# Attention phase: group loops written out in Python, the row-maximum turn as an F32R matmul against a rounded identity, and the first P·V block of each half-head issued later

A Trainium2 kernel in raw Bass, reviewed for correctness before it was run.

## The reference

~~~python
import numpy as np
import jax
import jax.numpy as jnp
def _softmax(x, axis=-1):
    return jax.nn.softmax(x, axis=axis)
def _gelu(x):
    return jax.nn.gelu(x, approximate=True)
def _silu(x):
    return jax.nn.silu(x)
def _sigmoid(x):
    return jax.nn.sigmoid(x)
def _layernorm(x, axis=-1, eps=1e-05):
    m = jnp.mean(x, axis=axis, keepdims=True)
    v = jnp.var(x, axis=axis, keepdims=True)
    return (x - m) / jnp.sqrt(v + eps)
def _scatter_add(tgt, idx, src, axis=0):
    return tgt.at[idx].add(src)
def _segment_sum(src, seg, n):
    return jax.ops.segment_sum(src, seg, n)
kernel_name = 'mk_prb_d1_jaxref_r4_5b9f2b'
def setup_inputs(seed: int=0):
    np.random.seed(seed)
    _w = jnp.asarray
    def _L0_attn_setup():
        import jax, jax.numpy as jnp
        import numpy as np
        HIDDEN = 256
        HEADS = 16
        HEAD_DIM = HIDDEN // HEADS
        SCALE = HEAD_DIM ** (-0.5)
        key = jax.random.key(seed)
        ks = jax.random.split(key, 9)
        init = 1.0 / np.sqrt(HIDDEN)
        hidden_states = jax.random.normal(ks[0], (8, 256, HIDDEN), dtype=jnp.float32)
        def lin(k):
            kw, kb = jax.random.split(k)
            W = jax.random.uniform(kw, (HIDDEN, HIDDEN), jnp.float32, -init, init)
            b = jax.random.uniform(kb, (HIDDEN,), jnp.float32, -init, init)
            return (W, b)
        Wq, bq = lin(ks[1])
        Wk, bk = lin(ks[2])
        Wv, bv = lin(ks[3])
        Wo, bo = lin(ks[4])
        return {'hidden_states': hidden_states, 'Wq': Wq, 'bq': bq, 'Wk': Wk, 'bk': bk, 'Wv': Wv, 'bv': bv, 'Wo': Wo, 'bo': bo}
    _L0_attn_in = _L0_attn_setup()
    def _L0_ffn_setup():
        import jax, jax.numpy as jnp
        import numpy as np
        import math
        GOLDEN_CENTER = 1.0 / math.e
        GOLDEN_LOWER = 0.5 - math.log(4.0 / 3.0)
        GOLDEN_UPPER = 0.5
        B, T, D = (4, 512, 256)
        E = 8
        I = 1024 // (E // 2)
        def _routing_weights(x, Wr, temperature):
            inh = jax.nn.sigmoid(x @ Wr / temperature)
            in_zone = (inh >= GOLDEN_LOWER) & (inh <= GOLDEN_UPPER)
            dist = jnp.abs(inh - GOLDEN_CENTER)
            w = jnp.exp(-dist / 0.1) * in_zone.astype(x.dtype)
            wsum = w.sum(axis=-1, keepdims=True)
            no_expert = wsum < 1e-08
            fb = jnp.exp(-dist / 0.3)
            _, top2 = jax.lax.top_k(fb, 2)
            fb_mask = jax.nn.one_hot(top2, E, dtype=x.dtype).sum(axis=-2)
            fb_w = fb * fb_mask
            fb_w = fb_w / jnp.clip(fb_w.sum(axis=-1, keepdims=True), 1e-08)
            w = jnp.where(no_expert, fb_w, w)
            wsum = w.sum(axis=-1, keepdims=True)
            return w / jnp.clip(wsum, 1e-08)
        key = jax.random.key(seed)
        k = jax.random.split(key, 6)
        s_d = 1.0 / math.sqrt(D)
        s_i = 1.0 / math.sqrt(I)
        return {'x': jax.random.normal(k[0], (B, T, D), jnp.float32), 'Wg': jax.random.normal(k[1], (E, D, I), jnp.float32) * s_d, 'Wu': jax.random.normal(k[2], (E, D, I), jnp.float32) * s_d, 'Wd': jax.random.normal(k[3], (E, I, D), jnp.float32) * s_i, 'Wr': jax.random.normal(k[4], (D, E), jnp.float32) * s_d, 'temperature': jnp.ones((1,), jnp.float32)}
    _L0_ffn_in = _L0_ffn_setup()
    _d = {'L0_attn_hidden_states': _L0_attn_in['hidden_states'], 'L0_attn_Wq': _L0_attn_in['Wq'], 'L0_attn_bq': _L0_attn_in['bq'], 'L0_attn_Wk': _L0_attn_in['Wk'], 'L0_attn_bk': _L0_attn_in['bk'], 'L0_attn_Wv': _L0_attn_in['Wv'], 'L0_attn_bv': _L0_attn_in['bv'], 'L0_attn_Wo': _L0_attn_in['Wo'], 'L0_attn_bo': _L0_attn_in['bo'], 'L0_ffn_Wg': _L0_ffn_in['Wg'], 'L0_ffn_Wu': _L0_ffn_in['Wu'], 'L0_ffn_Wd': _L0_ffn_in['Wd'], 'L0_ffn_Wr': _L0_ffn_in['Wr'], 'L0_ffn_temperature': _L0_ffn_in['temperature']}
    _x0 = _d['L0_attn_hidden_states']
    _d['L0_attn_hidden_states'] = jax.random.normal(jax.random.fold_in(jax.random.key(seed), 1), (2, 4096, 256), dtype=_x0.dtype)
    del _x0
    return _d
def reference(L0_attn_hidden_states, L0_attn_Wq, L0_attn_bq, L0_attn_Wk, L0_attn_bk, L0_attn_Wv, L0_attn_bv, L0_attn_Wo, L0_attn_bo, L0_ffn_Wg, L0_ffn_Wu, L0_ffn_Wd, L0_ffn_Wr, L0_ffn_temperature):
    def _L0_attn_ref(hidden_states, Wq, bq, Wk, bk, Wv, bv, Wo, bo):
        import jax, jax.numpy as jnp
        import numpy as np
        HIDDEN = 256
        HEADS = 16
        HEAD_DIM = HIDDEN // HEADS
        SCALE = HEAD_DIM ** (-0.5)
        b, s, d = hidden_states.shape
        q = (hidden_states @ Wq.T + bq).reshape(b, s, HEADS, HEAD_DIM)
        k = (hidden_states @ Wk.T + bk).reshape(b, s, HEADS, HEAD_DIM)
        v = (hidden_states @ Wv.T + bv).reshape(b, s, HEADS, HEAD_DIM)
        q = q * SCALE
        scores = jnp.einsum('bqhd,bkhd->bhqk', q, k)
        probs = jax.nn.softmax(scores.astype(jnp.float32), axis=-1).astype(scores.dtype)
        out = jnp.einsum('bhqk,bkhd->bqhd', probs, v).reshape(b, s, d)
        return out @ Wo.T + bo
    def _L0_ffn_ref(x, Wg, Wu, Wd, Wr, temperature):
        import jax, jax.numpy as jnp
        import numpy as np
        import math
        GOLDEN_CENTER = 1.0 / math.e
        GOLDEN_LOWER = 0.5 - math.log(4.0 / 3.0)
        GOLDEN_UPPER = 0.5
        B, T, D = (4, 512, 256)
        E = 8
        I = 1024 // (E // 2)
        def _routing_weights(x, Wr, temperature):
            inh = jax.nn.sigmoid(x @ Wr / temperature)
            in_zone = (inh >= GOLDEN_LOWER) & (inh <= GOLDEN_UPPER)
            dist = jnp.abs(inh - GOLDEN_CENTER)
            w = jnp.exp(-dist / 0.1) * in_zone.astype(x.dtype)
            wsum = w.sum(axis=-1, keepdims=True)
            no_expert = wsum < 1e-08
            fb = jnp.exp(-dist / 0.3)
            _, top2 = jax.lax.top_k(fb, 2)
            fb_mask = jax.nn.one_hot(top2, E, dtype=x.dtype).sum(axis=-2)
            fb_w = fb * fb_mask
            fb_w = fb_w / jnp.clip(fb_w.sum(axis=-1, keepdims=True), 1e-08)
            w = jnp.where(no_expert, fb_w, w)
            wsum = w.sum(axis=-1, keepdims=True)
            return w / jnp.clip(wsum, 1e-08)
        weights = _routing_weights(x, Wr, temperature)
        gate = jnp.einsum('btd,edi->beti', x, Wg)
        up = jnp.einsum('btd,edi->beti', x, Wu)
        h = jax.nn.silu(gate) * up
        e_out = jnp.einsum('beti,eid->betd', h, Wd)
        out = jnp.einsum('bte,betd->btd', weights, e_out)
        return out
    x = L0_attn_hidden_states
    xn = _layernorm(x, axis=-1)
    x = x + _L0_attn_ref(xn, L0_attn_Wq, L0_attn_bq, L0_attn_Wk, L0_attn_bk, L0_attn_Wv, L0_attn_bv, L0_attn_Wo, L0_attn_bo) + _L0_ffn_ref(xn, L0_ffn_Wg, L0_ffn_Wu, L0_ffn_Wd, L0_ffn_Wr, L0_ffn_temperature)
    return x
_drawn_inputs = setup_inputs
def setup_inputs(seed=0):
    import zlib
    import numpy as np
    out = dict(_drawn_inputs(seed))
    spreads = {}
    factors = {'L0_attn_Wq': 8.0,
     'L0_attn_bq': 8.0,
     'L0_attn_Wk': 8.0,
     'L0_attn_bk': 64.0,
     'L0_attn_Wv': 6.714,
     'L0_attn_bv': 2.761,
     'L0_attn_bo': 3.59}
    for name, (base, spread) in spreads.items():
        noise = np.random.default_rng([zlib.crc32(name.encode()), seed]).standard_normal(out[name].shape)
        drawn = base * np.exp(spread * noise) if base else spread * noise
        out[name] = jnp.asarray(drawn.astype(out[name].dtype))
    for name, factor in factors.items():
        out[name] = (out[name] * factor).astype(out[name].dtype)
    return out
~~~

## The kernel before

This version passed the check below.

Parts that the change does not touch are left out, as marked.

~~~python
import concourse.bass as bass
from concourse import mybir
from contextlib import ExitStack
F32 = mybir.dt.float32
BF16 = mybir.dt.bfloat16
F32R = mybir.dt.float32r
ALU = mybir.AluOpType
ACT = mybir.ActivationFunctionType
AX = mybir.AxisListType
P = 128
B, S, D = 2, 4096, 256
H, HD = 16, 16
E, FI = 8, 256
TOK = B * S
KC = D // P
GT = 512
NG = TOK // GT
GPB = S // GT
TPG = GT // P
NT = TOK // P
HEADS = B * H
KB = S // P
QH = S // 2
QSUB = QH // GT
QT = QH // P
MAXW = 1024
MAXU = S // MAXW
UNITS = QT * MAXU
AHEAD = 16
SUPERS = 2 * B * H
TERMS = 3 * HD
ROWSM = TERMS + 2
VC = 32
PRING = 16
STB = 3
SLOTS = KB * QSUB + 1
ROWS_AT = 26
DIVIDE_AT = 14
SCALE = HD ** -0.5
EPS = 1e-5
CENTER, LOWER, UPPER = 0.36787944117144233, 0.5 - 0.28768207245178085, 0.5
TINY = 1e-8
DMA = 16
def tools(nc, ctx):
    def sb(name, shape, dt):
        return ctx.enter_context(nc.sbuf_tensor(name, shape, dt))
    def pb(name, shape, dt):
        return ctx.enter_context(nc.psum_tensor(name, shape, dt))
    def sem(name):
        return ctx.enter_context(nc.semaphore(name))
    return sb, pb, sem
def wait_alone(engine, sem, value, passed):
    engine.wait_ge(sem, value)
    engine.sem_inc(passed, 1)
def product(nc, out, lhs, rhs, low_low=False):
    terms = [(a, b) for k in range(len(lhs)) for a, b in ((0, 0), (0, 1), (1, 0)) + (((1, 1),) if low_low else ())]
    terms = [(k, a, b) for k in range(len(lhs)) for a, b in terms[:len(terms) // len(lhs)]]
# ... lines 58 to 60 left out
def setup_phase(nc, a, c):
    with ExitStack() as ctx:
# ... lines 63 to 80 left out
        def _(sp):
            for n, name in enumerate(("Wq", "Wk", "Wv", "Wo")):
                sp.dma_start(wnat[:, n, :, :], a[name].rearrange("(c p) i -> p c i", p=P)).then_inc(s_w, DMA)
            sp.dma_start(bq[:, :], a["bq"].rearrange("(c p) -> p c", p=P), allow_slow_non_contiguous=True).then_inc(s_small, DMA)
            sp.dma_start(c.bk[:, :], a["bk"].rearrange("(c p) -> p c", p=P), allow_slow_non_contiguous=True).then_inc(s_small, DMA)
            sp.dma_start(c.bv[:, :], a["bv"].partition_broadcast(P)).then_inc(s_small, DMA)
            sp.dma_start(c.bo[:, :], a["bo"].partition_broadcast(P)).then_inc(s_small, DMA)
# ... lines 88 to 91 left out
        @block.gpsimd
        def _(pool):
            nc.gpsimd.memset(c.ident[:, :], 0.0).then_inc(s_zero, 1)
            nc.gpsimd.memset(c.before[:, :, :], 1.0).then_inc(s_zero, 1)
            pool.wait_ge(s_zero, 2)
            nc.gpsimd.affine_select(out=c.ident[:, :], in_=c.ident[:, :], compare_op=ALU.not_equal, fill=1.0,
                                    base=0, pattern=[[-1, P]], channel_multiplier=1).then_inc(s_id, 1)
            nc.gpsimd.affine_select(out=c.before[:, :, :], in_=c.before[:, :, :], compare_op=ALU.is_gt, fill=0.0,
                                    base=0, pattern=[[1, E], [-1, E]], channel_multiplier=0).then_inc(s_id, 1)
            pool.wait_ge(s_ehigh, 3 * 2)
            nc.gpsimd.tensor_tensor(c.experts[1][:, 2, E - 2:, :, :], raw[2][:, E - 2:, :, :], c.experts[0][:, 2, E - 2:, :, :], ALU.subtract).then_inc(s_id, 1)
        @block.tensor
        def _(pe):
            pe.wait_ge(s_id, 1)
            pe.wait_ge(s_w, 4 * DMA)
            for n in range(4):
                for i in range(KC):
                    u = KC * n + i
                    if u >= 2:
                        pe.wait_ge(s_low, u - 1)
                    for o in range(KC):
                        last = nc.tensor.transpose(psT[u % 2][:, o * P:(o + 1) * P], wnat[:, n, o, i * P:(i + 1) * P], c.ident[:, :])
                    last.then_inc(s_t, 1)
        @block.scalar
        def _(act):
            for u in range(4 * KC):
                act.wait_ge(s_t, u + 1)
                nc.scalar.activation(c.wT[u // KC][0][:, u % KC, :], psT[u % 2][:, 0:D], ACT.Identity,
                                     scale=SCALE if u < KC else 1.0).then_inc(s_high, 1)
            for n in range(3):
                act.wait_ge(s_raw[n], DMA)
                for e0 in (0, E // 2):
                    nc.scalar.activation(c.experts[0][:, n, e0:e0 + E // 2, :, :], raw[n][:, e0:e0 + E // 2, :, :], ACT.Identity).then_inc(s_ehigh, 1)
        @block.vector
        def _(dve):
# ... lines 127 to 146 left out
MISC = (("x", 0), ("x", 1), ("route", 0), ("q", 0), ("q", 1), ("k", 0), ("k", 1), ("v", 0), ("v", 1))
MISC_AFTER = {1: (0, 1), 2: (2,), 3: (3, 4), 5: (5, 6), 7: (7, 8)}
SPLITS = 2 * KC
LINKS = 25
def token_phase(nc, a, c):
    with ExitStack() as ctx:
# ... lines 153 to 197 left out
        block = ctx.enter_context(nc.Block())
        def rolled(engine, before, body):
            before()
            with engine.Fori(0, NG // 2 - 1) as gg:
# ... lines 202 to 208 left out
        def _(sp):
# ... lines 210 to 222 left out
            def before():
# ... lines 224 to 230 left out
                store_v(0)
            def body(g, par, last, more):
                if more:
                    sp.wait_ge(xn_done, g + 1)
# ... lines 235 to 250 left out
        @block.tensor
        def _(pe):
            def misc_unit(g, par, n, first):
                kind, i = MISC[n]
                if n >= 2 or not first:
                    pe.wait_ge(misc_free, g * len(MISC) + n - 1)
                bank = misc[(par * len(MISC) + n) % 2]
                if kind == "x":
                    pe.wait_ge(xn_done, g + 1)
                    for t in range(TPG):
                        last = nc.tensor.transpose(bank[:, t * P:(t + 1) * P], xn[:, t, i * P:(i + 1) * P], c.ident[:, :])
                elif kind == "route":
                    pe.wait_ge(misc_free, g * len(MISC) + KC)
                    for t in range(TPG):
                        last = product(nc, bank[:, t * E:(t + 1) * E], tile_of(xT[par], t), pieces(c.wr), low_low=True)
# ... lines 266 to 273 left out
            def gate_up(g, par, e):
                for half in range(KC):
                    pe.wait_ge(hid_ready, (g * E + e) * KC + half + 1)
                    for w, bank in ((0, gate[half]), (1, up[half])):
                        last = product(nc, bank[:, :], expert(w, e, half * P, P), pieces(xT[par]))
                    last.then_inc(gu_full, 1)
            def down_proj(g, e):
                idx = g * E + e
                pe.wait_ge(hl_ready, idx * KC + KC + 2)
                for hf in range(2):
                    pe.wait_ge(down_used, idx * 2 + hf + 1)
                    for j in range(2):
                        t = 2 * hf + j
                        last = product(nc, down[hf][:, j, :], tile_of(hid[e % 2], t), expert(2, e, 0, D))
                    last.then_inc(down_full, 1)
            def before():
                for n in range(len(MISC)):
                    misc_unit(0, 0, n, True)
            def body(g, par, last, more):
                for e in range(E):
                    gate_up(g, par, e)
# ... lines 295 to 301 left out
        @block.scalar
        def _(act):
            def root(g):
                act.wait_ge(stats_done, g + 1)
                nc.scalar.activation(std[:, :], mv[:, :, 1], ACT.Sqrt, bias=c.eps[:, 0:1]).then_inc(std_done, 1)
            def misc_unit(g, par, n):
                kind, i = MISC[n]
                if kind == "route":
                    act.wait_ge(misc_free, g * len(MISC) + n + 1)
                    nc.scalar.activation(rt[:, 1, :, :], rt[:, 0, :, :], ACT.Exp, scale=-1.0).then_inc(exp_given, 1)
                    act.wait_ge(dist_ready, g + 1)
                    nc.scalar.activation(rt[:, 6, :, :], rt[:, 5, :, :], ACT.Exp, scale=-1.0 / 0.1).then_inc(exp_given, 1)
                    nc.scalar.activation(rt[:, 7, :, :], rt[:, 5, :, :], ACT.Exp, scale=-1.0 / 0.3).then_inc(exp_given, 1)
                    return
                if kind == "v":
                    return
                act.wait_ge(misc_full, g * len(MISC) + n + 1)
                bank = misc[(par * len(MISC) + n) % 2]
                if kind == "x":
                    nc.scalar.activation(xT[par][0][:, i, :], bank[:, :], ACT.Identity).then_inc(xh_ready, 1)
                    return
                u = (0 if kind == "q" else KC) + i
                bias = c.bqs if kind == "q" else c.bk
                act.wait_ge(parts_stored[u % 2], (g * (SPLITS // 2) + u // 2 + 1) * DMA)
                nc.scalar.activation(part[u % 2][:, 0, :], bank[:, :], ACT.Identity, bias=bias[:, i:i + 1]).then_inc(high_given, 1)
            def before():
                root(0)
                for n in range(len(MISC)):
                    misc_unit(0, 0, n)
            def body(g, par, last, more):
                for e in range(E):
                    for half in range(KC):
                        act.wait_ge(gu_full, (g * E + e) * KC + half + 1)
                        nc.scalar.activation(gated[half][:, :], gate[half][:, :], ACT.Silu).then_inc(silu_done, 1)
                    for half in range(KC):
                        act.wait_ge(hid_ready, (g * E + e) * KC + half + 1 + 2)
                        nc.scalar.activation(hid[e % 2][0][:, half, :], hraw[half][:, :], ACT.Identity).then_inc(hh_ready, 1)
                    if not last:
                        if e == 0:
# ... lines 341 to 344 left out
        @block.gpsimd
        def _(pool):
            def base_start(g, par):
                pool.wait_ge(x_loaded[par], (g // 2 + 1) * DMA)
                pool.wait_ge(base_stored[par], (g // 2 + 1) * DMA)
                for t in range(TPG):
                    ins = nc.gpsimd.tensor_tensor(base[par][:, t, :], x_in[par][:, t, :], c.bo[:, :], ALU.add)
                ins.then_inc(base_init, 1)
            def before():
                pool.sem_inc(hl_ready, 2)
                base_start(0, 0)
            def body(g, par, last, more):
                for e in range(E):
                    for half in range(KC):
                        pool.wait_ge(hh_ready, (g * E + e) * KC + half + 1)
                        nc.gpsimd.tensor_tensor(hid[e % 2][1][:, half, :], hraw[half][:, :], hid[e % 2][0][:, half, :],
                                                ALU.subtract).then_inc(hl_ready, 1)
# ... lines 362 to 365 left out
        def _(dve):
# ... lines 367 to 433 left out
            def misc_unit(g, par, n):
                kind, i = MISC[n]
                if kind == "x":
                    dve.wait_ge(xh_ready, g * KC + i + 1)
                    nc.vector.tensor_tensor(xT[par][1][:, i, :], misc[(par * len(MISC) + n) % 2][:, :], xT[par][0][:, i, :],
                                            ALU.subtract).then_inc(misc_free, 1)
                elif kind == "route":
                    w, rtotal, over, link, count = route(g, par, n)
                    link(nc.vector.reciprocal(rs[:, 0, :], rtotal))
                    link(nc.vector.tensor_tensor(wts[par][:, :, :], w, over(rs[:, 0, :]), ALU.mult))
                    assert count[0] == LINKS, count
                elif kind in ("q", "k"):
                    u = (0 if kind == "q" else KC) + i
                    bias = c.bqs if kind == "q" else c.bk
                    dve.wait_ge(high_given, g * SPLITS + u + 1)
                    nc.vector.scalar_tensor_tensor(out=part[u % 2][:, 1, :], in0=misc[(par * len(MISC) + n) % 2][:, :], scalar=bias[:, i:i + 1],
                                                   in1=part[u % 2][:, 0, :].bitcast(F32), op0=ALU.add, op1=ALU.subtract).then_inc(misc_free, 1)
                elif kind == "v":
                    dve.wait_ge(misc_full, g * len(MISC) + n + 1)
                    bank = misc[(par * len(MISC) + n) % 2]
# ... lines 454 to 456 left out
            def add_expert(g, par, e):
                idx = g * E + e
                dve.wait_ge(down_used, idx * 2 + 2)
                if e == 0:
                    dve.wait_ge(base_init, g + 1)
                for hf in range(2):
                    dve.wait_ge(down_full, idx * 2 + hf + 1)
                    for j in range(2):
                        t = 2 * hf + j
                        ins = nc.vector.scalar_tensor_tensor(out=base[par][:, t, :], in0=down[hf][:, j, :], scalar=wts[par][:, t, e:e + 1],
                                                             in1=base[par][:, t, :], op0=ALU.mult, op1=ALU.add)
                    ins.then_inc(down_used, 1)
            def before():
                dve.sem_inc(hid_ready, 2)
                dve.sem_inc(down_used, 2)
                norm(0, 0, True)
                for n in range(len(MISC)):
                    misc_unit(0, 0, n)
            def body(g, par, last, more):
                for e in range(E):
                    for half in range(KC):
# ... lines 478 to 482 left out
                    if not last:
                        if e == 0:
                            norm(g + 1, 1 - par, False)
                        for n in MISC_AFTER.get(e, ()):
                            misc_unit(g + 1, 1 - par, n)
                add_expert(g, par, E - 1)
            rolled(dve, before, body)
def attention_phase(nc, a, c):
    with ExitStack() as ctx:
        sb, pb, sem = tools(nc, ctx)
        RING = 2
        kr = [sb(f"kr{i}", [P, S], F32R) for i in range(RING)]
        qr = [sb(f"qr{i}", [P, S], F32R) for i in range(RING)]
        pr = sb("pr", [P, PRING, GT], F32)
        vst = [sb(f"vst{i}", [P, KB, VC], F32) for i in range(RING)]
        oT = sb("oT", [P, GT], F32)
        mx = [sb(f"mx{i}", [P, QT, MAXU], F32) for i in range(2)]
        nm = sb("nm", [P, QT], F32)
        nmp = sb("nmp", [P, 2, QT], F32R)
        mrow = sb("mrow", [2 * QT, P], F32R)
        den = sb("den", [P, S // P], F32)
        rden = sb("rden", [P, S // P], F32)
        recs = sb("recs", [P, GT], F32)
        whole = sb("whole", [P, GT], F32)
        sc = [pb(f"sc{i}", [P, MAXW], F32) for i in range(2)]
        st = [pb(f"st{i}", [P, GT], F32) for i in range(STB)]
        pv = pb("pv", [P, GT], F32)
        qk_loaded = sem("qk_loaded")
        v_loaded = sem("v_loaded")
        ones_set = sem("ones_set")
        v_cols = sem("v_columns_set")
        sc_full = sem("sc_full")
        sc_read = sem("sc_read")
        max_chain = sem("max_chain")
        st_full = sem("st_full")
        st_read = sem("st_read")
        rows_in = sem("rows_in")
        pv_done = sem("pv_done")
        sums_ready = sem("sums_ready")
        sums_stored = sem("sums_stored")
        den_in = sem("den_in")
        den_inverted = sem("den_inverted")
        rden_stored = sem("rden_stored")
        parts_in = sem("sums_and_reciprocals_in")
        divided = sem("divided")
        attn_stored = sem("attn_stored")
        passed = sem("passed_a")
        QK_LOADS = 2 * 3 * 2
        V_LOADS = 4
        QK_EVERY, V_EVERY = 3, 5
        ROW_MOVES = 4
        SUM_STORES = 2 * QSUB
        PERH = 4
        PER = 2 * PERH
        LAST = HEADS // PERH - 1
        READ_PRE, PV_PRE, SC_PRE = STB, PRING // QSUB, 2
        block = ctx.enter_context(nc.Block())
        def rolled(engine, body):
            body(0, True, False)
            with engine.Fori(1, LAST) as i:
                body(i, False, False)
            body(LAST, False, True)
        def slot_of(kb, j, final=False):
            return QSUB * kb + j + (kb > ROWS_AT and not final)
        ROWS_SLOT = QSUB * (ROWS_AT + 1)
        @block.sync
        def _(sp):
            def load(n, par, piece):
                w, rest = divmod(QK_LOADS - 1 - piece, QK_LOADS // 2)
                grp, term = divmod(rest, 3)
                dst, hl = ((qr, (0, 1, 0)), (kr, (0, 0, 1)))[w]
                r0 = 64 * grp + HD * term
                sp.dma_start(dst[par][r0:r0 + HD, :].bitcast(F32), c.parts_d[w, hl[term], bass.ds(n * HD, HD), :]).then_inc(qk_loaded, DMA)
            def load_v(n, par, piece):
                kbs = KB // V_LOADS
                sp.dma_start(vst[par][:, piece * kbs:(piece + 1) * kbs, 0:HD],
                             c.v_d[bass.ds((n // H) * S + piece * kbs * P, kbs * P), bass.ds((n % H) * HD, HD)].rearrange("(t p) d -> p t d", p=P)
                             ).then_inc(v_loaded, DMA)
            def rows(par, hf):
                for grp in range(2):
                    for hl in range(2):
                        r = 64 * grp + TERMS + hl
                        sp.dma_start(qr[par][r:r + 1, hf * QH:(hf + 1) * QH].bitcast(F32).rearrange("r (t q) -> r t q", q=P),
                                     mrow[hl * QT:(hl + 1) * QT, :].bitcast(F32)).then_inc(rows_in, DMA)
            def sums(s, n, hf):
                wait_alone(sp, sums_ready, s + 2, passed)
                for j in range(QSUB):
                    cols = slice(hf * QH + j * GT, hf * QH + (j + 1) * GT)
                    sp.dma_start(c.sums_d[bass.ds(n * HD, HD), cols], oT[VC * j:VC * j + HD, :]).then_inc(sums_stored, DMA)
                    sp.dma_start(c.den_d[bass.ds(n, 1), cols], oT[VC * j + HD:VC * j + HD + 1, :]).then_inc(sums_stored, DMA)
# ... lines 573 to 580 left out
            rows(0, 0)
            def body(i, first, last):
                for q in range(PER):
                    s, n, par, hf = PER * i + q, PERH * i + q // 2, q // 2 % RING, q % 2
                    ending = last and q // 2 == PERH - 1
                    if hf == 0 and not ending:
                        wait_alone(sp, st_full, s * SLOTS + 1, passed)
                        wait_alone(sp, pv_done, s * KB + PV_PRE, passed)
                        for piece in range(QK_LOADS):
                            wait_alone(sp, pv_done, s * KB + PV_PRE + 1 + QK_EVERY * piece // 2, passed)
                            load(n + 1, 1 - par, piece)
                    if not (ending and hf):
                        wait_alone(sp, st_read, s * SLOTS + ROWS_SLOT + 2 + READ_PRE, passed)
                        rows(par if hf == 0 else 1 - par, 1 - hf)
                    sums(s, n, hf)
                    if hf == 0 and not ending:
                        for piece in range(V_LOADS):
                            wait_alone(sp, pv_done, (s + 1) * KB + PV_PRE + V_EVERY * (piece + 1), passed)
                            load_v(n + 1, 1 - par, piece)
            rolled(sp, body)
            sp.wait_ge(sums_stored, (SUPERS * SUM_STORES + 1) * DMA)
        @block.gpsimd
        def _(pool):
            for t in kr:
                nc.gpsimd.memset(t[:, :].bitcast(F32), 1.0).then_inc(ones_set, 1)
            for t in vst:
                nc.gpsimd.memset(t[:, :, HD:HD + 1], 1.0).then_inc(v_cols, 1)
                nc.gpsimd.memset(t[:, :, HD + 1:VC], 0.0).then_inc(v_cols, 1)
            def divide(n):
                wait_alone(pool, sums_stored, ((n + 1) * 2 * SUM_STORES + 1) * DMA, passed)
                nc.gpsimd.dma_start(den[:, :], c.den_d[bass.ds(n, 1), :].rearrange("o (p f) -> (o p) f", p=P)).then_inc(den_in, DMA)
                wait_alone(pool, den_inverted, n + 1, passed)
                nc.gpsimd.dma_start(c.rden_d[bass.ds(n, 1), :].rearrange("o (p f) -> (o p) f", p=P), rden[:, :]).then_inc(rden_stored, DMA)
                nc.gpsimd.dma_start(whole[:, :], c.sums_d[bass.ds(n * HD, HD), :].rearrange("r (x t) -> r x t", t=GT)).then_inc(parts_in, DMA)
                wait_alone(pool, rden_stored, (n + 1) * DMA, passed)
                nc.gpsimd.dma_start(recs[:, :], c.rden_d[bass.ds(n, 1), :].rearrange("o (x t) -> o x t", t=GT).broadcast_to([HD, S // GT, GT])).then_inc(parts_in, DMA)
                wait_alone(pool, parts_in, (n + 1) * 2 * DMA, passed)
                nc.gpsimd.tensor_tensor(whole[:, :], whole[:, :], recs[:, :], ALU.mult).then_inc(divided, 1)
                wait_alone(pool, divided, n + 1, passed)
                nc.gpsimd.dma_start(c.attn_d[bass.ds(n * HD, HD), :].rearrange("r (x t) -> r x t", t=GT), whole[:, :]).then_inc(attn_stored, DMA)
                wait_alone(pool, attn_stored, (n + 1) * DMA, passed)
            with pool.Fori(0, HEADS) as n:
                divide(n)
        @block.tensor
        def _(pe):
            def max_unit(g, u, par, hf):
                t, k = divmod(u, MAXU)
                q0 = hf * QH + t * P
                pe.wait_ge(sc_read, g - 1 + SC_PRE)
                for grp in range(2):
                    r0, k0 = 64 * grp, k * MAXW + grp * GT
                    last = nc.tensor.matmul(sc[u % 2][:, grp * GT:(grp + 1) * GT], qr[par][r0:r0 + TERMS, q0:q0 + P],
                                            kr[par][r0:r0 + TERMS, k0:k0 + GT], start=True, stop=True)
                last.then_inc(sc_full, 1)
            def score_pair(s, kb, j0, par, hf, final):
                x = slot_of(kb, j0, final)
                pe.wait_ge(st_read, s * SLOTS + x + 1 - STB + 2 + READ_PRE)
                for grp in range(2):
                    r0, q0 = 64 * grp, hf * QH + (j0 + grp) * GT
                    nc.tensor.matmul(st[(x + grp) % STB][:, :], kr[par][r0:r0 + ROWSM, kb * P:(kb + 1) * P],
                                     qr[par][r0:r0 + ROWSM, q0:q0 + GT], start=True, stop=True).then_inc(st_full, 1)
            def turned():
                nc.tensor.transpose(st[ROWS_SLOT % STB][0:2 * QT, 0:P], nmp[:, :, :].rearrange("p h t -> p (h t)").bitcast(F32),
                                    c.ident[:, :]).then_inc(st_full, 1)
            def times_v(s, kb, par, final, half):
                cols = slice(half * GT // 2, (half + 1) * GT // 2)
                if half == 0:
                    pe.wait_ge(st_read, s * SLOTS + slot_of(kb, QSUB - 1, final) + 2 + READ_PRE)
                for j in range(QSUB):
                    last = nc.tensor.matmul(pv[VC * j:VC * (j + 1), cols], vst[par][:, kb, :], pr[:, (QSUB * kb + j) % PRING, cols],
                                            start=(kb == 0 and half == 0), stop=(kb == KB - 1), skip_group_check=True)
                if half:
                    last.then_inc(pv_done, 1)
            pe.sem_inc(pv_done, PV_PRE)
            pe.wait_ge(qk_loaded, QK_LOADS * DMA)
            for u in range(UNITS + 2):
                max_unit(u, u % UNITS, 0, u // UNITS)
            pe.wait_ge(max_chain, 3)
            turned()
            for u in range(UNITS + 2, UNITS + AHEAD):
                max_unit(u, u % UNITS, 0, u // UNITS)
            def body(i, first, last):
                for q in range(PER):
                    s, n, par, hf = PER * i + q, PERH * i + q // 2, q // 2 % RING, q % 2
                    ending = last and q // 2 == PERH - 1
                    for kb in range(KB):
                        if kb == 0:
                            pe.wait_ge(rows_in, (s + 1) * ROW_MOVES * DMA)
                        if hf == 0 and not ending and 2 * kb + AHEAD == UNITS:
                            pe.wait_ge(qk_loaded, (n + 2) * QK_LOADS * DMA)
                        for half in range(2):
                            score_pair(s, kb, 2 * half, par, hf, ending and hf)
                            u = 2 * kb + AHEAD + half
                            to = q + 1 + u // UNITS
                            if not (last and to >= PER):
                                max_unit(UNITS * (s + 1) + u, u % UNITS, to // 2 % RING, to % 2)
                            if kb == 0:
                                if not (first and q == 0):
                                    times_v(s - 1, KB - 1, par if hf else 1 - par, False, half)
                                if half and hf == 0:
                                    pe.wait_ge(v_loaded, (n + 1) * V_LOADS * DMA)
                            else:
                                if kb == 1 and half == 0:
                                    pe.wait_ge(sums_ready, s + 1)
                                times_v(s, kb - 1, par, ending and hf, half)
                        if kb == ROWS_AT and not (ending and hf):
                            pe.wait_ge(max_chain, 3 * (s + 1) + 3)
                            pe.wait_ge(st_read, s * SLOTS + ROWS_SLOT - STB + 2 + READ_PRE)
                            turned()
            rolled(pe, body)
            for half in range(2):
                times_v(SUPERS - 1, KB - 1, RING - 1, True, half)
        @block.scalar
        def _(act):
            act.sem_inc(st_read, READ_PRE)
            act.sem_inc(sums_ready, 1)
            def rows_kept():
                nc.scalar.activation(mrow[:, :], st[ROWS_SLOT % STB][0:2 * QT, 0:P], ACT.Identity).then_inc(st_read, 1)
            def sums_kept(s):
                act.wait_ge(pv_done, (s + 1) * KB + PV_PRE)
                act.wait_ge(sums_stored, (s * SUM_STORES + 1) * DMA)
                nc.scalar.activation(oT[:, :], pv[:, :], ACT.Identity).then_inc(sums_ready, 1)
            act.wait_ge(st_full, 1)
            rows_kept()
            def body(i, first, last):
                for q in range(PER):
                    s, hf = PER * i + q, q % 2
                    for kb in range(KB):
                        act.wait_ge(pv_done, s * KB + kb + 1)
                        for j in range(QSUB):
                            x = slot_of(kb, j, last and q == PER - 1)
                            act.wait_ge(st_full, s * SLOTS + x + 2)
                            nc.scalar.activation(pr[:, (QSUB * kb + j) % PRING, :], st[x % STB][:, :], ACT.Exp).then_inc(st_read, 1)
                        if kb == 0 and not (first and q == 0):
                            sums_kept(s - 1)
                        if kb == ROWS_AT and not (last and q == PER - 1):
                            act.wait_ge(rows_in, (s + 1) * ROW_MOVES * DMA)
                            act.wait_ge(st_full, s * SLOTS + ROWS_SLOT + 2)
                            rows_kept()
            rolled(act, body)
            sums_kept(SUPERS - 1)
        @block.vector
        def _(dve):
            dve.sem_inc(sc_read, SC_PRE)
            def max_unit(g, u, par):
                dve.wait_ge(sc_full, g + 1)
                nc.vector.reduce_max(mx[par][:, u // MAXU, u % MAXU:u % MAXU + 1], sc[u % 2][:, :], AX.X).then_inc(sc_read, 1)
            def negated(s, par):
                dve.wait_ge(sc_read, (s + 1) * UNITS + SC_PRE)
                nc.vector.tensor_reduce(nm[:, :], mx[par][:, :, :], AX.X, ALU.max, negate=True).then_inc(max_chain, 1)
            def high_part(s):
                dve.wait_ge(max_chain, 3 * s + 1)
                nc.vector.tensor_copy(nmp[:, 0, :], nm[:, :]).then_inc(max_chain, 1)
            def low_part(s):
                dve.wait_ge(max_chain, 3 * s + 2)
                nc.vector.tensor_tensor(nmp[:, 1, :], nm[:, :], nmp[:, 0, :], ALU.subtract).then_inc(max_chain, 1)
            def inverted(n):
                dve.wait_ge(den_in, (n + 1) * DMA)
# ... lines 739 to 746 left out
            for u in range(AHEAD):
                max_unit(UNITS + u, u, 1)
            def body(i, first, last):
                for q in range(PER):
                    s = PER * i + q
                    for kb in range(KB):
                        for half in range(2):
                            u = 2 * kb + AHEAD + half
                            to = q + 1 + u // UNITS
                            if not (last and to >= PER):
                                max_unit(UNITS * (s + 1) + u, u % UNITS, to % 2)
                            if last and q == PER - 1:
                                continue
                            if u == UNITS:
                                negated(s + 1, (q + 1) % 2)
                            if u == UNITS + 1:
                                dve.wait_ge(st_full, s * SLOTS + 1)
                                high_part(s + 1)
                            if u == UNITS + 2:
                                low_part(s + 1)
                        if kb == DIVIDE_AT and q % 2 == 0 and not (first and q == 0):
                            inverted(PERH * i + q // 2 - 1)
            rolled(dve, body)
            inverted(HEADS - 1)
def output_phase(nc, a, c):
    with ExitStack() as ctx:
        sb, pb, sem = tools(nc, ctx)
        DEEP = 4
        base = [sb(f"o_base{i}", [P, TPG, D], F32) for i in range(DEEP)]
        attn = [sb(f"attn{i}", [P, KC, GT], F32) for i in range(DEEP)]
        attT = [[sb(f"attT{i}{hl}", [P, KC, GT], F32R) for hl in range(2)] for i in range(2)]
        ob = [[pb(f"ob{i}{k}", [P, 2, D], F32) for k in range(2)] for i in range(2)]
        base_in = [sem(f"base_in{i}") for i in range(DEEP)]
        attn_in = [sem(f"attn_in{i}") for i in range(DEEP)]
        stored = [sem(f"stored{i}") for i in range(DEEP)]
        high_ready = sem("attT_high_ready")
        low_ready = sem("attT_low_ready")
        ob_full = sem("ob_full")
# ... lines 785 to 800 left out
        @block.gpsimd
        def _(pool):
            for g in range(NG):
                pool.wait_ge(sum_ready, g + 1)
                nc.gpsimd.dma_start(tokens_of(a["out"], g), base[g % DEEP][:, :, :]).then_inc(stored[g % DEEP], DMA)
        @block.tensor
        def _(pe):
            for g in range(NG):
                pe.wait_ge(low_ready, (g + 1) * KC)
                if g >= 2:
                    pe.wait_ge(sum_ready, g - 1)
                for t in range(TPG):
                    last = product(nc, ob[g % 2][t // 2][:, t % 2, :], [[v[:, k, t * P:(t + 1) * P] for v in attT[g % 2]] for k in range(KC)],
                                   [[v[:, k, :] for v in c.woT] for k in range(KC)])
                last.then_inc(ob_full, 1)
        @block.scalar
        def _(act):
            for g in range(NG):
                act.wait_ge(attn_in[g % DEEP], (g // DEEP + 1) * DMA)
                if g >= 2:
                    act.wait_ge(ob_full, g - 1)
                for k in range(KC):
                    nc.scalar.activation(attT[g % 2][0][:, k, :], attn[g % DEEP][:, k, :], ACT.Identity).then_inc(high_ready, 1)
        @block.vector
        def _(dve):
# ... lines 826 to 844 left out
def layer(nc, x, Wq, bq, Wk, bk, Wv, bv, Wo, bo, Wg, Wu, Wd, Wr, temperature, out):
# ... lines 846 to 848 left out
    c.parts_d = nc.dram_tensor("parts_d", (2, 2, B * D, S), F32, kind="Internal").ap()
    c.sums_d = nc.dram_tensor("sums_d", (B * D, S), F32, kind="Internal").ap()
    c.den_d = nc.dram_tensor("den_d", (HEADS, S), F32, kind="Internal").ap()
    c.rden_d = nc.dram_tensor("rden_d", (HEADS, S), F32, kind="Internal").ap()
    c.attn_d = nc.dram_tensor("attn_d", (B * D, S), F32, kind="Internal").ap()
    c.base_d = nc.dram_tensor("base_d", (TOK, D), F32, kind="Internal").ap()
    c.v_d = nc.dram_tensor("v_d", (TOK, D), F32, kind="Internal").ap()
# ... lines 856 to 872 left out
_INS = ["L0_attn_hidden_states", "L0_attn_Wq", "L0_attn_bq", "L0_attn_Wk", "L0_attn_bk", "L0_attn_Wv", "L0_attn_bv", "L0_attn_Wo",
        "L0_attn_bo", "L0_ffn_Wg", "L0_ffn_Wu", "L0_ffn_Wd", "L0_ffn_Wr", "L0_ffn_temperature"]
def kernel(**inputs):
# ... lines 876 to 880 left out
    for name in _INS:
        arr = _np.ascontiguousarray(inputs[name])
        arrays[f"in_{name}"] = arr
        args.append(nc.dram_tensor(f"in_{name}", arr.shape, mybir.dt.from_np(arr.dtype), kind="ExternalInput").ap())
    args.append(nc.dram_tensor("out_0", (B, S, D), F32, kind="ExternalOutput").ap())
# ... lines 886 to 888 left out
~~~

## The change

The attention phase drops its hardware loops, so every engine's program is laid out straight with constant wait values and addresses. The turn of the negated row maxima becomes an ordinary F32R matmul against `identr`, instead of an F32 transpose with a bitcast operand. On TensorE, both halves of the first P·V block of each half-head now come after the second score pair of `kb == 1`. That second score pair therefore no longer stands behind `pe.wait_ge(sums_ready, s + 1)` and half 0 in TensorE's order.

~~~diff
--- before.py
+++ after.py
@@ -499,8 +499,9 @@
         mx = [sb(f"mx{i}", [P, QT, MAXU], F32) for i in range(2)]
         nm = sb("nm", [P, QT], F32)
         nmp = sb("nmp", [P, 2, QT], F32R)
         mrow = sb("mrow", [2 * QT, P], F32R)
+        identr = sb("identr", [P, P], F32R)
         den = sb("den", [P, S // P], F32)
         rden = sb("rden", [P, S // P], F32)
         recs = sb("recs", [P, GT], F32)
         whole = sb("whole", [P, GT], F32)
@@ -517,8 +518,9 @@
         st_full = sem("st_full")
         st_read = sem("st_read")
         rows_in = sem("rows_in")
         pv_done = sem("pv_done")
+        identr_set = sem("identr_set")
         sums_ready = sem("sums_ready")
         sums_stored = sem("sums_stored")
         den_in = sem("den_in")
         den_inverted = sem("den_inverted")
@@ -536,13 +538,11 @@
         PER = 2 * PERH
         LAST = HEADS // PERH - 1
         READ_PRE, PV_PRE, SC_PRE = STB, PRING // QSUB, 2
         block = ctx.enter_context(nc.Block())
-        def rolled(engine, body):
-            body(0, True, False)
-            with engine.Fori(1, LAST) as i:
-                body(i, False, False)
-            body(LAST, False, True)
+        def in_turn(body):
+            for i in range(LAST + 1):
+                body(i, i == 0, i == LAST)
         def slot_of(kb, j, final=False):
             return QSUB * kb + j + (kb > ROWS_AT and not final)
         ROWS_SLOT = QSUB * (ROWS_AT + 1)
         @block.sync
@@ -596,9 +596,9 @@
                     if hf == 0 and not ending:
                         for piece in range(V_LOADS):
                             wait_alone(sp, pv_done, (s + 1) * KB + PV_PRE + V_EVERY * (piece + 1), passed)
                             load_v(n + 1, 1 - par, piece)
-            rolled(sp, body)
+            in_turn(body)
             sp.wait_ge(sums_stored, (SUPERS * SUM_STORES + 1) * DMA)
         @block.gpsimd
         def _(pool):
             for t in kr:
@@ -618,9 +618,9 @@
                 nc.gpsimd.tensor_tensor(whole[:, :], whole[:, :], recs[:, :], ALU.mult).then_inc(divided, 1)
                 wait_alone(pool, divided, n + 1, passed)
                 nc.gpsimd.dma_start(c.attn_d[bass.ds(n * HD, HD), :].rearrange("r (x t) -> r x t", t=GT), whole[:, :]).then_inc(attn_stored, DMA)
                 wait_alone(pool, attn_stored, (n + 1) * DMA, passed)
-            with pool.Fori(0, HEADS) as n:
+            for n in range(HEADS):
                 divide(n)
         @block.tensor
         def _(pe):
             def max_unit(g, u, par, hf):
@@ -639,10 +639,10 @@
                     r0, q0 = 64 * grp, hf * QH + (j0 + grp) * GT
                     nc.tensor.matmul(st[(x + grp) % STB][:, :], kr[par][r0:r0 + ROWSM, kb * P:(kb + 1) * P],
                                      qr[par][r0:r0 + ROWSM, q0:q0 + GT], start=True, stop=True).then_inc(st_full, 1)
             def turned():
-                nc.tensor.transpose(st[ROWS_SLOT % STB][0:2 * QT, 0:P], nmp[:, :, :].rearrange("p h t -> p (h t)").bitcast(F32),
-                                    c.ident[:, :]).then_inc(st_full, 1)
+                nc.tensor.matmul(st[ROWS_SLOT % STB][0:2 * QT, 0:P], nmp[:, :, :].rearrange("p h t -> p (h t)"), identr[:, :],
+                                 start=True, stop=True).then_inc(st_full, 1)
             def times_v(s, kb, par, final, half):
                 cols = slice(half * GT // 2, (half + 1) * GT // 2)
                 if half == 0:
                     pe.wait_ge(st_read, s * SLOTS + slot_of(kb, QSUB - 1, final) + 2 + READ_PRE)
@@ -655,8 +655,9 @@
             pe.wait_ge(qk_loaded, QK_LOADS * DMA)
             for u in range(UNITS + 2):
                 max_unit(u, u % UNITS, 0, u // UNITS)
             pe.wait_ge(max_chain, 3)
+            pe.wait_ge(identr_set, 1)
             turned()
             for u in range(UNITS + 2, UNITS + AHEAD):
                 max_unit(u, u % UNITS, 0, u // UNITS)
             def body(i, first, last):
@@ -678,23 +679,26 @@
                                 if not (first and q == 0):
                                     times_v(s - 1, KB - 1, par if hf else 1 - par, False, half)
                                 if half and hf == 0:
                                     pe.wait_ge(v_loaded, (n + 1) * V_LOADS * DMA)
-                            else:
-                                if kb == 1 and half == 0:
-                                    pe.wait_ge(sums_ready, s + 1)
+                            elif kb > 1:
                                 times_v(s, kb - 1, par, ending and hf, half)
+                            elif half:
+                                pe.wait_ge(sums_ready, s + 1)
+                                for first_half in range(2):
+                                    times_v(s, 0, par, ending and hf, first_half)
                         if kb == ROWS_AT and not (ending and hf):
                             pe.wait_ge(max_chain, 3 * (s + 1) + 3)
                             pe.wait_ge(st_read, s * SLOTS + ROWS_SLOT - STB + 2 + READ_PRE)
                             turned()
-            rolled(pe, body)
+            in_turn(body)
             for half in range(2):
                 times_v(SUPERS - 1, KB - 1, RING - 1, True, half)
         @block.scalar
         def _(act):
             act.sem_inc(st_read, READ_PRE)
             act.sem_inc(sums_ready, 1)
+            nc.scalar.activation(identr[:, :], c.ident[:, :], ACT.Identity).then_inc(identr_set, 1)
             def rows_kept():
                 nc.scalar.activation(mrow[:, :], st[ROWS_SLOT % STB][0:2 * QT, 0:P], ACT.Identity).then_inc(st_read, 1)
             def sums_kept(s):
                 act.wait_ge(pv_done, (s + 1) * KB + PV_PRE)
@@ -716,9 +720,9 @@
                         if kb == ROWS_AT and not (last and q == PER - 1):
                             act.wait_ge(rows_in, (s + 1) * ROW_MOVES * DMA)
                             act.wait_ge(st_full, s * SLOTS + ROWS_SLOT + 2)
                             rows_kept()
-            rolled(act, body)
+            in_turn(body)
             sums_kept(SUPERS - 1)
         @block.vector
         def _(dve):
             dve.sem_inc(sc_read, SC_PRE)
@@ -765,9 +769,9 @@
                             if u == UNITS + 2:
                                 low_part(s + 1)
                         if kb == DIVIDE_AT and q % 2 == 0 and not (first and q == 0):
                             inverted(PERH * i + q // 2 - 1)
-            rolled(dve, body)
+            in_turn(body)
             inverted(HEADS - 1)
 def output_phase(nc, a, c):
     with ExitStack() as ctx:
         sb, pb, sem = tools(nc, ctx)
~~~

## The check

The check is the build for the chip, then a run in the instruction-level simulator with its race detector on. The run must end, and the outputs must be finite and agree with the reference within bounds. The ways it can end:

A. it passes
B. a data race: two accesses to the same memory (SBUF, PSUM or DRAM) that nothing orders, a PSUM bank conflict among them
C. a semaphore race: a wait that different increments can meet, or an increment or clear that is not ordered with a wait and can change what the wait sees
D. deadlock or hang: instructions wait on each other for ever, whether the build finds the cycle, the simulator stops, or the run times out
E. NaN or inf turns up in an output or on the way
F. wrong values: finite, but they differ from the reference by more than the check allows
G. a read of memory that was never written or still holds another tile's data, or an access out of bounds
H. the build refuses the kernel: no space, an operand or instruction that the hardware rules do not allow, or a check of the builder such as low-precision accumulation
I. the chip stops the program with an error

## The review, before the run

**Moved P·V block (riskiest).** At `kb == 1` TensorE now issues `score_pair(s, 1, 0)`, a max unit, `score_pair(s, 1, 2)` and another max unit. Only then does it reach `pe.wait_ge(sums_ready, s + 1)` and both halves of `times_v(s, 0, ...)`.
- The new dependence is `score_pair(s, 1, 2)` at x = 6. It waits for st_read ≥ 129s + 6 + 1 - 3 + 2 + 3 = 129s + 9, which means slots 0..4 are read (3 preset, 1 for the first rows).
- Slot 4 is read by ScalarE at kb = 1, after `sums_kept(s - 1)`. That copy needs pv_done ≥ 32s + 4, and the last `times_v(s - 1, KB - 1, ...)` was issued at kb = 0, earlier in TensorE's order. It also needs the stores of super s - 2, which SP issues without needing any P·V product of super s.
- ScalarE's ring guard `act.wait_ge(pv_done, s * KB + kb + 1)` asks for 32s + 2 at kb = 1, and 32s + 4 is already there. It first needs P·V (s, 0) at kb = 4, and TensorE issues that at kb = 1. No cycle.

**`pv` bank.** ScalarE reads it in `sums_kept`, and TensorE overwrites it only after `sums_ready` ≥ s + 1 (1 preset plus s copies). The wait still precedes both halves. Half 0 still comes first with `start=True` in each of the four quadrants. The bits in the other 256 columns are then clear, so half 1 overwrites, as the Trainium skill's "PSUM — Partial Sum Buffer" page describes. `pv_done` still rises once per kb, after half 1.

**`pr` ring.** There are 16 slots, 4 per kb. `times_v(s, 0)` reads slots 0..3 and waits for st_read ≥ 129s + 8. Reuse at kb = 4 waits for its `pv_done`.

**`kr`, `qr`, `vst` reloads.** SP's waits on `pv_done` are unchanged, and TensorE's increment for (s, 0), on half 1, still comes behind the same instructions in its order as before. The loads still wait for the same products. The last K/Q piece waits for the product of kb = 16, well before the row move at slot 108.

**`turned`.** `lhs` is `nmp` as [128, 32], `rhs` is `identr` [128, 128], and the output is [32, 128], the same shape and place as before.
- `nmp` is already written as F32R by VectorE, so multiplying by 1.0 and adding zeros preserves the stored values. All 128 partitions are written and finite, so no NaN spreads through the zero products.
- Both operands are F32R and the output is F32 PSUM, as in `max_unit`.
- Bank st[108 % 3] = st[0] keeps its `st_read` guard. `high_part` still waits for `st_full` before it rewrites `nmp`.

**`identr`.** It is written once by ScalarE from `c.ident`, a product of the setup phase. `pe.wait_ge(identr_set, 1)` stands before the first `turned()`, and later uses follow in TensorE's order. `identr_set` has one increment and one wait.

**Space.** The attention tensors shown come to 114,112 bytes per partition, plus 512 for `identr`. The expert pieces (about 96 KiB if both are four-byte) could not have shared SBUF with this phase even before, so they should be gone by then. The PSUM set is unchanged: 4 + 3 + 1 = 8 banks.

**Loops written out.** `range(LAST + 1)` gives i = 0..7 with the same `first` and `last` flags. Bodies 0 and 7 already ran with Python integers.
- `divide(n)` now gets integers through the same `bass.ds` slices. Its chain of waits ends in `attn_stored`, so `whole`, `recs`, `den` and `rden` are free each trip.
- Semaphore totals are the same as in the rolled form, about 8,260 for `st_read` and 8,208 for `sums_stored`. No cross-engine barrier visible in `rolled` is lost.

**Least trusted.** The `kb == 1` reorder deserves the least trust for correctness; the counts above close it. Next is program size: eight bodies in place of three, roughly 33,000 matmuls for TensorE. The number of executed matmuls is unchanged, but the build is heavier.

Chances: A 0.87, B 0.03, C 0.01, D 0.04, E 0.01, F 0.01, G 0.01, H 0.02, I 0.00.

Forecast: A.

## The result

The version passed the check. It also gave the right result on a Trainium2 chip.

## An earlier try

An earlier version of this change failed with a data race:

~~~text
PsumBankConflict: PSUM bank conflict (core 0): Activation READ(pv) and the earlier PE WRITE(pv) both use PSUM bank 7, partitions 0-31, and nothing orders them: the earlier instruction is PE instruction #8247 and engine Activation is only synchronized with PE instructions through #8242. Two engines may not access one 2048-byte PSUM bank within the same 32-partition quadrant at the same time, reads included and whether or not their bytes overlap (here partitions 0-31 on PE and 0-127 on Activation): the bank is one single-ported RAM per partition and the hardware does not arbitrate. On trn2 the NEFF runs to completion and NRT reports TRAINIUM_NC_ERROR_TYPE_PSUM_COLLISION (NRT_EXEC_COMPLETED_WITH_ERR, code 1004), a colliding read can return corrupted data and a colliding Activation or DVE write is mostly dropped; measured for every pairing of a PE write, an Activation read or write and a DVE read or write in one block, clean across quadrants and across banks. Order the two with a semaphore wait, or put them on different banks. (neuron-cc's scheduler fences such pairs, in a pass concourse does not run; Tile serializes the accesses to each PSUM bank.)
[cut]
~~~

From that version to this one:

~~~diff
--- before.py
+++ after.py
@@ -513,19 +513,18 @@
         ones_set = sem("ones_set")
         v_cols = sem("v_columns_set")
         sc_full = sem("sc_full")
         sc_read = sem("sc_read")
         max_chain = sem("max_chain")
         st_full = sem("st_full")
         st_read = sem("st_read")
         rows_in = sem("rows_in")
         pv_done = sem("pv_done")
-        first_half = sem("first_half_of_sums")
         identr_set = sem("identr_set")
         sums_ready = sem("sums_ready")
         sums_stored = sem("sums_stored")
         den_in = sem("den_in")
         den_inverted = sem("den_inverted")
         rden_stored = sem("rden_stored")
         parts_in = sem("sums_and_reciprocals_in")
         divided = sem("divided")
         attn_stored = sem("attn_stored")
@@ -560,19 +559,19 @@
                              c.v_d[bass.ds((n // H) * S + piece * kbs * P, kbs * P), bass.ds((n % H) * HD, HD)].rearrange("(t p) d -> p t d", p=P)
                              ).then_inc(v_loaded, DMA)
             def rows(par, hf):
                 for grp in range(2):
                     for hl in range(2):
                         r = 64 * grp + TERMS + hl
                         sp.dma_start(qr[par][r:r + 1, hf * QH:(hf + 1) * QH].bitcast(F32).rearrange("r (t q) -> r t q", q=P),
                                      mrow[hl * QT:(hl + 1) * QT, :].bitcast(F32)).then_inc(rows_in, DMA)
             def sums(s, n, hf):
-                wait_alone(sp, sums_ready, 2 * s + 4, passed)
+                wait_alone(sp, sums_ready, s + 2, passed)
                 for j in range(QSUB):
                     cols = slice(hf * QH + j * GT, hf * QH + (j + 1) * GT)
                     sp.dma_start(c.sums_d[bass.ds(n * HD, HD), cols], oT[VC * j:VC * j + HD, :]).then_inc(sums_stored, DMA)
                     sp.dma_start(c.den_d[bass.ds(n, 1), cols], oT[VC * j + HD:VC * j + HD + 1, :]).then_inc(sums_stored, DMA)
             sp.sem_inc(sums_stored, DMA)
             sp.wait_ge(ones_set, 2)
             for piece in range(QK_LOADS):
                 load(0, 0, piece)
             sp.wait_ge(v_cols, 4)
@@ -646,20 +645,18 @@
             def times_v(s, kb, par, final, half):
                 cols = slice(half * GT // 2, (half + 1) * GT // 2)
                 if half == 0:
                     pe.wait_ge(st_read, s * SLOTS + slot_of(kb, QSUB - 1, final) + 2 + READ_PRE)
                 for j in range(QSUB):
                     last = nc.tensor.matmul(pv[VC * j:VC * (j + 1), cols], vst[par][:, kb, :], pr[:, (QSUB * kb + j) % PRING, cols],
                                             start=(kb == 0 and half == 0), stop=(kb == KB - 1), skip_group_check=True)
                 if half:
                     last.then_inc(pv_done, 1)
-                elif kb == KB - 1:
-                    last.then_inc(first_half, 1)
             pe.sem_inc(pv_done, PV_PRE)
             pe.wait_ge(qk_loaded, QK_LOADS * DMA)
             for u in range(UNITS + 2):
                 max_unit(u, u % UNITS, 0, u // UNITS)
             pe.wait_ge(max_chain, 3)
             pe.wait_ge(identr_set, 1)
             turned()
             for u in range(UNITS + 2, UNITS + AHEAD):
                 max_unit(u, u % UNITS, 0, u // UNITS)
@@ -677,64 +674,61 @@
                             u = 2 * kb + AHEAD + half
                             to = q + 1 + u // UNITS
                             if not (last and to >= PER):
                                 max_unit(UNITS * (s + 1) + u, u % UNITS, to // 2 % RING, to % 2)
                             if kb == 0:
                                 if not (first and q == 0):
                                     times_v(s - 1, KB - 1, par if hf else 1 - par, False, half)
                                 if half and hf == 0:
                                     pe.wait_ge(v_loaded, (n + 1) * V_LOADS * DMA)
-                            else:
-                                if kb == 1:
-                                    pe.wait_ge(sums_ready, 2 * s + 1 + half)
+                            elif kb > 1:
                                 times_v(s, kb - 1, par, ending and hf, half)
+                            elif half:
+                                pe.wait_ge(sums_ready, s + 1)
+                                for first_half in range(2):
+                                    times_v(s, 0, par, ending and hf, first_half)
                         if kb == ROWS_AT and not (ending and hf):
                             pe.wait_ge(max_chain, 3 * (s + 1) + 3)
                             pe.wait_ge(st_read, s * SLOTS + ROWS_SLOT - STB + 2 + READ_PRE)
                             turned()
             in_turn(body)
             for half in range(2):
                 times_v(SUPERS - 1, KB - 1, RING - 1, True, half)
         @block.scalar
         def _(act):
             act.sem_inc(st_read, READ_PRE)
-            act.sem_inc(sums_ready, 2)
+            act.sem_inc(sums_ready, 1)
             nc.scalar.activation(identr[:, :], c.ident[:, :], ACT.Identity).then_inc(identr_set, 1)
             def rows_kept():
                 nc.scalar.activation(mrow[:, :], st[ROWS_SLOT % STB][0:2 * QT, 0:P], ACT.Identity).then_inc(st_read, 1)
-            def sums_kept(s, half):
-                cols = slice(half * GT // 2, (half + 1) * GT // 2)
-                if half == 0:
-                    act.wait_ge(first_half, s + 1)
-                    act.wait_ge(sums_stored, (s * SUM_STORES + 1) * DMA)
-                else:
-                    act.wait_ge(pv_done, (s + 1) * KB + PV_PRE)
-                nc.scalar.activation(oT[:, cols], pv[:, cols], ACT.Identity).then_inc(sums_ready, 1)
+            def sums_kept(s):
+                act.wait_ge(pv_done, (s + 1) * KB + PV_PRE)
+                act.wait_ge(sums_stored, (s * SUM_STORES + 1) * DMA)
+                nc.scalar.activation(oT[:, :], pv[:, :], ACT.Identity).then_inc(sums_ready, 1)
             act.wait_ge(st_full, 1)
             rows_kept()
             def body(i, first, last):
                 for q in range(PER):
                     s, hf = PER * i + q, q % 2
                     for kb in range(KB):
                         act.wait_ge(pv_done, s * KB + kb + 1)
                         for j in range(QSUB):
                             x = slot_of(kb, j, last and q == PER - 1)
                             act.wait_ge(st_full, s * SLOTS + x + 2)
                             nc.scalar.activation(pr[:, (QSUB * kb + j) % PRING, :], st[x % STB][:, :], ACT.Exp).then_inc(st_read, 1)
-                            if kb == 0 and j % 2 and not (first and q == 0):
-                                sums_kept(s - 1, j // 2)
+                        if kb == 0 and not (first and q == 0):
+                            sums_kept(s - 1)
                         if kb == ROWS_AT and not (last and q == PER - 1):
                             act.wait_ge(rows_in, (s + 1) * ROW_MOVES * DMA)
                             act.wait_ge(st_full, s * SLOTS + ROWS_SLOT + 2)
                             rows_kept()
             in_turn(body)
-            for half in range(2):
-                sums_kept(SUPERS - 1, half)
+            sums_kept(SUPERS - 1)
         @block.vector
         def _(dve):
             dve.sem_inc(sc_read, SC_PRE)
             def max_unit(g, u, par):
                 dve.wait_ge(sc_full, g + 1)
                 nc.vector.reduce_max(mx[par][:, u // MAXU, u % MAXU:u % MAXU + 1], sc[u % 2][:, :], AX.X).then_inc(sc_read, 1)
             def negated(s, par):
                 dve.wait_ge(sc_read, (s + 1) * UNITS + SC_PRE)
                 nc.vector.tensor_reduce(nm[:, :], mx[par][:, :, :], AX.X, ALU.max, negate=True).then_inc(max_chain, 1)
~~~

## Which parts matter

Each of these was run through the same check:

- the change without its part at lines 622 to 644 (from `with pool.Fori(0, HEADS) as n:`) of the kernel before: passed the check
- the change without its part at lines 659 to 686 (from `turned()`) of the kernel before: failed with a data race ("RaceCondition: Single-core race (core 0) / READ(identr) without proper synchronization with prior op WRITE(identr) which is Activation instruction #687, but this READ is only synchronized with Activation instructions through #686. / Prior Instruction I-51476 : ACT Activation out=[dt.float32r@identr_set:[[128, 128], [1, 128]]] in=[dt.float32@ident_set:[[128, 128], [1, 128]], 0, 1, 0] func=ActivationFunctionType.Identity  update:S[identr_set]++1")

## Why

**`pv` between TensorE and ScalarE.** This is the place that decides, and the earlier try shows the slip.
- The earlier try copied `pv` by column halves. Of the last block's P·V products, ScalarE's first copy waited only for those behind `first_half`, which TensorE raised on the half-0 matmuls. The half-1 matmuls of that block came later in TensorE's order and wrote the same bank. The tool reported "Activation READ(pv) and the earlier PE WRITE(pv) both use PSUM bank 7, partitions 0-31, and nothing orders them".
- Separate columns did not help. The Trainium skill's "PSUM — Partial Sum Buffer" page counts a collision by bank and 32-partition quadrant, whatever bytes are touched.
- Now `act.wait_ge(pv_done, (s + 1) * KB + PV_PRE)` holds the one full copy until both halves of the last block are done, because, past its preset, `pv_done` rises only with the last matmul of half 1.
- In the other direction, `pe.wait_ge(sums_ready, s + 1)` stands before both halves of `times_v(s, 0, ...)`. One preset plus s copies gives exactly s + 1, so the copy for s - 1 is finished.
- The earlier try also let half 0 go at `2 * s + 1`, after only one of the two copies of s - 1. By reading, that is a second conflict of the same kind; no run shows it alone.

**`identr`.** ScalarE writes it and TensorE first reads it in the `turned()` before the loop. The waits ahead of that read are on `qk_loaded`, `sc_read` and `max_chain`, which come from SP's DMAs and VectorE. None of them covers ScalarE's copy. Only `pe.wait_ge(identr_set, 1)` does. The run without lines 659 to 686 failed on exactly this: "READ(identr) without proper synchronization with prior op WRITE(identr)".

**Liveness of the later P·V block.** `score_pair(s, 1, 2)` has x = 6 and waits for `st_read` at 129s + 9, that is, slots 0 to 4 read.
- ScalarE reads slot 4 after `sums_kept(s - 1)`. That copy needs `pv_done` at 32s + 4, and the products behind it stand at kb = 0, earlier in TensorE's order.
- ScalarE first needs the (s, 0) product at kb = 4, for 32s + 5, and TensorE issues it at kb = 1.
- Had this block and all later ones of the half-head stood after the second score pair of kb = 4, that pair would wait for slot 16 while ScalarE's slot 16 waited for this block. That deadlock is not run.

**Accumulation in `pv`.** Half 0 still goes first with `start=True`, and half 1 overwrites columns whose bits are then clear. In the reverse order half 1 would add onto the previous sums, and half 0's `start=True` would then clear the bits of its columns, so the next block's half 1 would overwrite them and the first block's product would be lost there (not run).

**What the runs leave open.** The run without lines 622 to 644 kept both the Pool `Fori` and the F32 transpose, and passed. So neither of those two edits is needed to pass. The run without lines 659 to 686 removed the `identr_set` wait together with the P·V reorder, so it says nothing about the old P·V order beside the other edits. Writing out the loops of SP, TensorE, ScalarE and VectorE was not run alone.

## On a chip

The version also gave the right result on a Trainium2 chip, so the values are settled for that run. Whether every chip run overlaps the engines in the same way is not shown; by the "PSUM — Partial Sum Buffer" page a bank collision needs accesses that meet in time, so an unordered pair can come out right in one run, and the guarantee for `pv` rests on the `pv_done` and `sums_ready` waits in the code.

## The review in hindsight

The forecast was right. The deciding step was the `pv` paragraph: TensorE "overwrites it only after `sums_ready` ≥ s + 1 (1 preset plus s copies). The wait still precedes both halves." Together with the wait of `sums_kept` on `pv_done`, this closes the bank in both directions, and those are the two orders the earlier try had loosened. The liveness count for x = 6 also stands.

The treatment of `identr` was correct but thin. It named the wait without saying why no other wait would serve. The other waits before the first `turned()` are raised by SP's DMAs and VectorE only, and in the run without lines 659 to 686 the read of `identr` was unordered. That `c.ident`, "a product of the setup phase", is finished before this phase reads it rests on phase ordering that lies in lines left out above; the pass bears it out.

## What to carry to other kernels

When an evacuation of a PSUM bank is split by columns to start sooner, check the bank and quadrant instead of the columns: see that every matmul into that bank and quadrant is ordered, before or after, against every read there. When a new SBUF constant is written by one engine and read by another, list the waits before the first read and see whether any, directly or through another engine, follows the completion of the write. If none does and no all-engine barrier (such as a Block exit) stands between the write and the read, the read is unordered and needs such a wait or barrier.
